# A change to a kernel

A Trainium2 kernel in raw Bass. Each change is traced through the code before it is run; then its result is given, and at the end why.

## The inputs

From the reference program:

~~~python
kernel_name = 'mk_macaron_d1_jaxref_r8_55cd96'
~~~

The reference program's inputs, by name, type and shape:

~~~text
L0_attn_x: float32 [8, 512, 128]
L0_attn_w_qkv: float32 [3072, 128]
L0_attn_w_fproj: float32 [64, 32]
L0_attn_b_fproj: float32 [64]
L0_attn_w_out: float32 [128, 1024]
L0_attn_b_out: float32 [128]
L0_ffn_gate_w: float32 [8, 128]
L0_ffn_we_gate: float32 [8, 128, 128]
L0_ffn_we_up: float32 [8, 128, 128]
L0_ffn_we_down: float32 [8, 128, 128]
L0_ffn_ws_gate: float32 [256, 128]
L0_ffn_ws_up: float32 [256, 128]
L0_ffn_ws_down: float32 [128, 256]
~~~

## The kernel

This version passes the check below. Parts that the changes do not touch are left out, as marked.

~~~python
from contextlib import ExitStack
import concourse.bass as bass
from concourse import mybir
F32 = mybir.dt.float32
F32R = mybir.dt.float32r
BF16 = mybir.dt.bfloat16
I32 = mybir.dt.int32
ALU = mybir.AluOpType
ACT = mybir.ActivationFunctionType
AX = mybir.AxisListType
P = 128
B, T, D = 8, 512, 128
TT = T // P
HEADS, DH = 16, 64
INNER = HEADS * DH
PAIRS = HEADS // 2
NF = 32
E, NSH, TOPK = 8, 2, 2
GROUPS = NSH + E
CAPACITY = -(-5 * B * T * TOPK // (4 * E))
EPS = 1e-5
QSCALE = DH ** -0.5
UNITS = 2 * TT
PARTS = 4
# ... lines 25 to 33 left out
class Steps:
    def __init__(self, eng, sem, base=0):
        self.eng, self.sem, self.base, self.n = eng, sem, base, 0
    def mark(self, ins):
        ins.then_inc(self.sem, 1)
        self.n += 1
    def wait(self):
        self.eng.wait_ge(self.sem, self.base + self.n)
# ... lines 42 to 44 left out
def macaron(nc, x, w_gate_up, w_down, gate_t, w_qk, w_v, w_out, b_out, fproj, bproj,
            rope, fourier, consts, consts_b, sel, out):
    with ExitStack() as ctx:
        def sb(name, shape, dt=F32):
            return ctx.enter_context(nc.sbuf_tensor(name, shape, dt))
        def sem(name):
            return ctx.enter_context(nc.semaphore(name))
        x_tok = sb("x_tok", [P, B, TT, D])
# ... lines 53 to 56 left out
        gate_w = sb("gate_w", [P, E])
        gate_hi = sb("gate_hi", [P, E], F32R)
        gate_lo = sb("gate_lo", [P, E], F32R)
        qk_hi = sb("qk_hi", [P, PAIRS, PARTS, P], F32R)
        qk_lo = sb("qk_lo", [P, PAIRS, PARTS, P], F32R)
        v_hi = sb("v_hi", [P, INNER], F32R)
        v_lo = sb("v_lo", [P, INNER], F32R)
        wo = sb("wo", [P, PAIRS, D])
        bo = sb("bo", [P, 1])
        rope_t = sb("rope_t", [P, 2, T])
        fenc = sb("fenc", [P, 2, T])
        ident = sb("ident", [P, P])
# ... lines 69 to 71 left out
        lower = sb("lower", [P, E, E])
        sel_b = sb("sel_b", [P, E, P], BF16)
        x_hi = sb("x_hi", [P, T], F32R)
        x_lo = sb("x_lo", [P, T], F32R)
# ... lines 76 to 85 left out
        v_all = work[:, 0:4096].rearrange("p (t n) -> p t n", t=TT)
        pt = work[:, 4096:].rearrange("p (g h k q) -> p g h k q", g=2, h=2, k=TT)
        st_qk = work[:, 0:PAIRS * PARTS * P].rearrange("p (a b n) -> p a b n", a=PAIRS, b=PARTS)
        st_v = work[:, 4096:4096 + INNER]
        st_gu = work[:, 4096 + INNER:4096 + INNER + 2 * GROUPS * P]
        prob = sb("prob", [P, NP, T])
        act_g, prod = prob[:, 0:2, :], prob[:, 2:4, :]
        comb_t = sb("comb_t", [P, T], BF16)
# ... lines 94 to 102 left out
        o_t = sb("o_t", [P, 2, T])
        q_st = sb("q_st", [P, 2, 2, T], F32R)
        k_hh = sb("k_hh", [P, 2, 2, T], F32R)
        k_ll = sb("k_ll", [P, 2, 2, T], F32R)
        hid_hi, hid_lo = k_hh[:, 0], k_ll[:, 0]
        rope_tmp = sb("rope_tmp", [P, PARTS, T])
        neg_max = sb("neg_max", [P, 2, UNITS])
        den = sb("den", [P, 2, UNITS])
        rec = sb("rec", [P, 3, UNITS])
        rec3 = sb("rec3", [P, 2, SPLIT3, 2, TT], BF16)
        rec_all = sb("rec_all", [P, T])
        st_down = work[:, 4096 + INNER + 2 * GROUPS * P:4096 + INNER + 3 * GROUPS * P]
        free = 4096 + INNER + 3 * GROUPS * P
        fourier_s, fproj_s = work[0:NF, free:free + T], work[0:NF, free + T:free + T + P]
# ... lines 117 to 122 stand in the diff
        dve_step = {ph: sem(f"dve_step_{ph}") for ph in ("setup", "f1", "att", "f2")}
        stored = sem("stored")
        q_split = sem("q_split")
        k_own_low = sem("k_own_low")
        k_far_high = sem("k_far_high")
        block = ctx.enter_context(nc.Block())
# ... lines 129 to 136 stand in the diff
                sp.dma_start(x_tok[:, b], x[b].rearrange("(t p) d -> p t d", p=P)).then_inc(in_x, 16)
            sp.dma_start(work[:, 0:PAIRS * PARTS * P], w_qk).then_inc(in_att, 16)
# ... lines 139 to 176 stand in the diff
            if n == 0:
                for t in range(TT):
                    steps.mark(nc.vector.bn_stats(stats[:, t, :], xb(t)))
            elif n == 1:
                steps.mark(nc.vector.tensor_tensor(mv[:, :, 0], even[:, :, 1], odd[:, :, 1], ALU.add))
                steps.mark(nc.vector.tensor_tensor(mv[:, :, 1], even[:, :, 1], odd[:, :, 1], ALU.subtract))
                steps.mark(nc.vector.tensor_tensor(ve[:], even[:, :, 2], odd[:, :, 2], ALU.add))
            elif n == 2:
                steps.mark(nc.vector.tensor_scalar(mean[:], mv[:, :, 0], 0.5, None, ALU.mult))
                steps.mark(nc.vector.tensor_scalar(rs[:], ve[:], 1.0 / D, EPS, ALU.mult, ALU.add))
                steps.mark(nc.vector.tensor_tensor(nt[:, 0, :], mv[:, :, 1], mv[:, :, 1], ALU.mult))
            elif n == 3:
                steps.mark(nc.vector.scalar_tensor_tensor(ve[:], nt[:, 0, :], 0.25, rs[:], ALU.mult, ALU.add))
            elif n == 4:
                steps.mark(nc.vector.tensor_scalar(rsi[:], ve[:].bitcast(I32), 1, None, ALU.logical_shift_right))
            elif n == 5:
                steps.mark(nc.vector.tensor_scalar(rs[:].bitcast(I32), rsi[:], -1, RSQRT_MAGIC, ALU.mult, ALU.add))
            elif n < LN_STAGES - 1:
                if n % 3 == 0:
                    steps.mark(nc.vector.tensor_tensor(nt[:, 0, :], ve[:], rs[:], ALU.mult))
                    steps.mark(nc.vector.tensor_scalar(nt[:, 2, :], rs[:], -0.5, None, ALU.mult))
                elif n % 3 == 1:
                    steps.mark(nc.vector.tensor_tensor(nt[:, 1, :], nt[:, 0, :], rs[:], ALU.mult))
                else:
                    steps.mark(nc.vector.scalar_tensor_tensor(rs[:], nt[:, 1, :], -3.0, nt[:, 2, :],
                                                              ALU.add, ALU.mult))
            else:
                for t in range(TT):
                    last = nc.vector.tensor_scalar(xn[:, t, :], xb(t), mean[:, t:t + 1], rs[:, t:t + 1],
                                                   ALU.subtract, ALU.mult)
# ... lines 207 to 213 left out
        def ffn(tag, last, follow=None):
            s = {n: sem(f"{tag}_{n}") for n in (
# ... lines 216 to 219 left out
            G, U, C = (bank[0], bank[1]), (bank[2], bank[3]), (bank[4], bank[5])
            Y, M = bank[6], bank[7]
            YT = C[1]
            M_log = M[:, 0:TT * E]
            M_comb = M[0:SPLIT3 * E, 0:T // 2].bitcast(BF16)
            step_sem, route_sem = dve_step[tag], sem(f"{tag}_route_step")
            x2_hi, x2_lo = q_st[:, 0], q_st[:, 1]
            hid = work[:, 4096 + INNER:4096 + INNER + NH * T].rearrange("p (n t) -> p n t", n=NH)
# ... lines 228 to 230 left out
            NORM_EARLY_AT = {5: range(0, 1), 6: range(1, 4), 7: range(4, 7), 8: range(7, 9), 9: range(9, 11)}
            NORM_AT = {0: range(11, 13), 1: range(13, 15), 2: range(15, 16)}
            ROUTE_EARLY_AT = {6: range(0, 2), 7: range(2, 5), 8: range(5, 6), 9: range(6, 8)}
            ROUTE_AT = {0: range(8, 14), 1: range(14, 20)}
            FRONT_AT, GATE_AT, LOGITS_AT, EXP_AT, POSITIONS_AT, COMBINE_AT = 4, 6, 6, 7, 2, 3
            def groups(eng, step, end):
                for k in range(OPEN):
                    step(0, k, False, True)
                with eng.Fori(0, B - 1) as b:
# ... lines 240 to 243 left out
                for k in range(OPEN, GROUPS):
                    step(B - 1, k, True, False)
                end(B)
# ... lines 247 to 250 left out
            def of_batch(ap, b):
                return ap[:, bass.ds(b & 1, 1), :].rearrange("p a t -> p (a t)")
            def pe(pe):
                def front(b):
                    pe.wait_ge(s["xn_ready"], b + 1)
                    for t in range(TT):
                        ins = nc.tensor.transpose(M[:, t * P:(t + 1) * P], xn[:, t, :], ident[:])
                    ins.then_inc(s["xt_ps"], 1)
                def gate(b):
                    pe.wait_ge(s["x_hi_ready"], b + 1)
                    pe.wait_ge(s["x_lo_ready"], b + 1)
                    for n, (w, a) in enumerate(((gate_hi, x2_hi), (gate_hi, x2_lo), (gate_lo, x2_hi))):
                        ins = nc.tensor.matmul(M[0:E, :], w[:], of_batch(a, b), start=(n == 0), stop=(n == 2))
                    ins.then_inc(s["logits_t"], 1)
                def turn_logits(b):
                    pe.wait_ge(s["logits_copied"], b + 1)
                    for t in range(TT):
                        ins = nc.tensor.transpose(M[:, t * P:(t + 1) * P], log_t[:, t * P:(t + 1) * P], ident[:])
                    ins.then_inc(s["logits"], 1)
# ... lines 270 to 308 left out
                def project(b, k, before):
# ... lines 310 to 312 left out
                    for n, (w, a) in enumerate(((down_hi, hid_hi), (down_lo, hid_hi), (down_hi, hid_lo))):
                        ins = nc.tensor.matmul(Y[:], w[:, k, :], a[:, k % 2, :], start=(k == 0 and n == 0),
                                               stop=(k == GROUPS - 1 and n == 2))
                    ins.then_inc(s["y_ps"], 1)
                def transpose_y(b):
                    pe.wait_ge(s["y_copied"], b)
                    pe.wait_ge(s["hidden"], b * E)
                    for t in range(TT):
                        ins = nc.tensor.transpose(YT[:, t * P:(t + 1) * P], y_f[:, t * P:(t + 1) * P], ident[:])
                    ins.then_inc(s["yt_ps"], 1)
                def between(b, k, before, more):
                    if k == GATE_AT and more:
                        gate(b + 1)
# ... lines 326 to 333 left out
                def step(b, k, before, more):
# ... lines 335 to 339 left out
                    if follow and not more:
                        follow["tensor"](pe, k)
                    if more:
                        if k == FRONT_AT:
                            front(b + 1)
                        if k == LOGITS_AT:
                            turn_logits(b + 1)
                def end(b):
                    weights(b - 1, GROUPS - 2)
                    weights(b - 1, GROUPS - 1)
                    for k in range(LAG_Y):
# ... lines 351 to 364 stand in the diff
                    act.wait_ge(s["xt_ps"], b + 1)
                    nc.scalar.activation(of_batch(x2_hi, b), M[:], ACT.Copy).then_inc(s["x_hi_ready"], 1)
                def copy_logits(b):
                    act.wait_ge(s["logits_t"], b + 1)
                    nc.scalar.activation(log_t, M[:], ACT.Copy).then_inc(s["logits_copied"], 1)
                def exponentials(b):
                    act.wait_ge(s["shifted"], b + 1)
                    nc.scalar.activation(route[:, 1], route[:, 0], ACT.Exp).then_inc(s["exps"], 1)
# ... lines 373 to 377 left out
                def hidden_high(b, k, before):
# ... lines 379 to 384 left out
                    nc.scalar.activation(hid_hi[:, k % 2, :], hid[:, k % NH, :], ACT.Copy)\
                      .then_inc(s["hid_hi_ready"], 1)
                def copy_y(b):
                    act.wait_ge(s["y_ps"], b * GROUPS)
                    nc.scalar.activation(y_f, Y[:], ACT.Copy, scale=0.5).then_inc(s["y_copied"], 1)
                def step(b, k, before, more):
                    silu(b, k, before)
                    if more:
                        if k == FRONT_AT:
                            x_high(b + 1)
                        if k == EXP_AT:
                            exponentials(b + 1)
                    if before or k >= 2:
                        hidden_high(*behind(b, k, 2), before)
                    if k == 2 and before:
# ... lines 400 to 405 stand in the diff
                    hidden_high(b - 1, GROUPS - 2, True)
# ... lines 407 to 412 stand in the diff
                    act.wait_ge(q_split, B * PAIRS)
                    act.wait_ge(k_own_low, B * PAIRS)
                    act.wait_ge(k_far_high, B * PAIRS)
                groups(act, step, end)
            def dve(dve):
                big, small_t = (lambda n: route[:, n]), (lambda n: small[:, n, :])
                per_e = lambda ap: ap.unsqueeze(2).broadcast_to([P, TT, E])
                logits = M[:].rearrange("p (t c) -> p t c", t=TT)[:, :, 0:E]
                before_it = M_log.rearrange("p (t e) -> p t e", e=E)
                def x_low(b):
                    dve.wait_ge(s["x_hi_ready"], b + 1)
                    nc.vector.tensor_tensor(of_batch(x2_lo, b), M[:], of_batch(x2_hi, b),
                                            ALU.subtract).then_inc(s["x_lo_ready"], 1)
                def route_stage(n, b):
# ... lines 427 to 431 left out
                    elif n == 1:
                        tt(big(0), logits, per_e(small_t(0)), ALU.subtract).then_inc(s["shifted"], 1)
# ... lines 434 to 438 left out
                    elif n == 4:
                        routed.mark(tt(big(2), big(1), per_e(small_t(2)), ALU.mult))
# ... lines 441 to 445 left out
                    elif n == 6:
                        routed.mark(tt(pair_ge[:], pair_ge[:], lower[:].unsqueeze(1).broadcast_to([P, TT, E, E]),
                                      ALU.mult))
# ... lines 449 to 454 left out
                    elif n == 10:
                        dve.wait_ge(s["masks"], b + 1)
                        routed.mark(tt(big(4), big(2), mask_b[:], ALU.mult))
# ... lines 458 to 465 left out
                    elif n == 14:
                        routed.mark(tt(big(5), big(4), per_e(small_t(5)), ALU.mult))
                    elif n == 15:
                        dve.wait_ge(s["pos"], b + 1)
                        routed.mark(nc.vector.scalar_tensor_tensor(big(6), before_it, float(CAPACITY), big(5),
                                                                  ALU.is_lt, ALU.mult))
# ... lines 472 to 475 left out
                    elif n == 17:
                        routed.mark(tt(big(7), big(6), comb3[:, :, 0, :], ALU.subtract))
                    elif n == 18:
                        routed.mark(nc.vector.tensor_copy(comb3[:, :, 1, :], big(7)))
                    else:
                        tt(comb3[:, :, 2, :], big(7), comb3[:, :, 1, :], ALU.subtract).then_inc(s["comb_parts"], 1)
# ... lines 482 to 486 left out
                def gated(b, k, before):
# ... lines 488 to 496 left out
                    nc.vector.tensor_tensor(dst, act_g[:, k % 2, :], U[k % 2][:],
                                            ALU.mult).then_inc(s["gated"], 1)
                def weighted(b, k):
# ... lines 500 to 503 left out
                    nc.vector.tensor_tensor(hid[:, k % NH, :], prod[:, k % 2, :], C[k % 2][:],
                                            ALU.mult).then_inc(s["hidden"], 1)
                def residual(b):
                    dve.wait_ge(s["yt_ps"], b)
                    xb = x_tok[:, bass.ds(b - 1, 1), :, :].rearrange("p a t d -> p (a t d)")
                    nc.vector.tensor_tensor(xb, YT[:], xb, ALU.add).then_inc(s["x_done"], 1)
                    dve.wait_ge(s["x_done"], b)
                def norm_and_route(norms, b_norm, routes, b_route):
                    for n in range(max(len(norms), len(routes))):
                        if n < len(routes):
                            route_stage(routes[n], b_route)
                        if n < len(norms):
                            ins = norm_stage(steps, norms[n], x_tile(b_norm & (B - 1)))
                            if ins is not None:
                                ins.then_inc(s["xn_ready"], 1)
                def step(b, k, before, more):
                    if k == 3 and before:
                        residual(b)
                    gated(b, k, before)
                    if k == 0 and before:
# ... lines 524 to 529 stand in the diff
                        norm_and_route(NORM_EARLY_AT.get(k, ()), b + 2, ROUTE_EARLY_AT.get(k, ()), b + 1)
# ... lines 531 to 536 stand in the diff
                    weighted(b - 1, GROUPS - 1)
                    residual(b)
                steps, routed = Steps(dve, step_sem), Steps(dve, route_sem)
                routed.mark(nc.vector.memset(count[:], 0.0))
                routed.mark(nc.vector.memset(count_b[:], 0.0))
# ... lines 542 to 556 stand in the diff
                first, first_routed = steps.n, routed.n
                with dve.Fori(0, B - 1) as b:
                    steps = Steps(dve, step_sem, b * LN_STEPS + first)
                    routed = Steps(dve, route_sem, b * ROUTE_STEPS + first_routed)
                    for k in range(OPEN, GROUPS):
                        step(b, k, True, True)
                    for k in range(OPEN):
                        step(b + 1, k, True, True)
                    assert (steps.n, routed.n) == (LN_STEPS, ROUTE_STEPS), (steps.n, routed.n)
                for k in range(OPEN, GROUPS):
                    step(B - 1, k, True, False)
                end(B)
            def pool(pool):
                def hidden_low(b, k, before):
# ... lines 571 to 573 left out
                    nc.gpsimd.tensor_tensor(hid_lo[:, k % 2, :], hid[:, k % NH, :], hid_hi[:, k % 2, :],
                                            ALU.subtract).then_inc(s["hid_lo_ready"], 1)
                for k in range(2):
                    hidden_low(0, k, False)
                with pool.Fori(0, B - 1) as b:
# ... lines 579 to 582 left out
                for k in range(2, GROUPS):
                    hidden_low(B - 1, k, True)
            def sync(sp):
                if last:
                    with sp.Fori(0, B) as b:
                        sp.wait_ge(s["x_done"], b + 1)
                        sp.dma_start(out[bass.ds(b, 1)].rearrange("a (t p) d -> p (a t) d", p=P),
                                     x_tok[:, bass.ds(b, 1)].rearrange("p a t d -> p (a t) d")).then_inc(stored, 16)
                    sp.wait_ge(stored, 16 * B)
            early_steps = []
            def early_norm(dve, n):
                if n == 0:
                    early_steps.append(Steps(dve, step_sem))
                ins = norm_stage(early_steps[0], n, lambda t: x_tok[:, 0, t, :])
                if ins is not None:
                    ins.then_inc(s["xn_ready"], 1)
            return dict(tensor=pe, scalar=act, vector=dve, gpsimd=pool, sync=sync, early_norm=early_norm, x_done=s["x_done"])
        def attention():
            s = {n: sem(f"att_{n}") for n in (
# ... lines 602 to 605 left out
            S, PT = (bank[0], bank[1]), (bank[2], bank[3])
            O, R, J, Y = bank[4], bank[5], bank[6], bank[7]
            R_t = R[0:SPLIT3 * UNITS, 0:P // 2].bitcast(BF16)
            y_end = prob[:, 0, :]
            rec_t = comb_t[:, 0:P]
            step_sem, pool_step = dve_step["att"], sem("pool_step")
            ORDER = (2, 3, 0, 1)
            OWN = (slice(0, DH), slice(DH, P))
# ... lines 614 to 619 stand in the diff
            OPEN_AT = 4
            OPEN = 3
            FRONT_PAIR, FRONT_UNIT = PAIRS - 2, 4
            NORM_AT = [(j, u) for j in range(OPEN, FRONT_PAIR) for u in (1, 3, 5, 6, 7)] + [(FRONT_PAIR, 1)]
# ... lines 624 to 631 stand in the diff
                if k == EARLY_FRONT:
                    pe.wait_ge(s["xn_ready"], 1)
# ... lines 634 to 649 stand in the diff
            def early_dve(dve, k):
                if k == OPEN_AT:
                    early_steps.append(Steps(dve, step_sem))
                for n in EARLY_NORM.get(k, ()):
# ... lines 654 to 669 stand in the diff
            def pairs(eng, pair, end):
                for j in range(OPEN):
                    pair(0, j, min(j, 2), True)
                with eng.Fori(0, B - 1) as b:
                    for j in range(OPEN, PAIRS):
                        pair(b, j, 2, True)
                    for j in range(OPEN):
                        pair(b + 1, j, 2, True)
                for j in range(OPEN, PAIRS):
                    pair(B - 1, j, 2, False)
                end(B - 1)
            def unit_of(b, j, u):
                return b * (PAIRS * UNITS) + (j * UNITS + u)
            def pe(pe):
                def front(b):
                    pe.wait_ge(s["xn_ready"], b + 1)
                    for t in range(TT):
                        ins = nc.tensor.transpose(J[:, t * P:(t + 1) * P], xn[:, t, :], ident[:])
                    ins.then_inc(s["xt_ps"], 1)
                def roped(b, j, i):
                    pe.wait_ge(s["roped"], b * (PAIRS * PARTS) + (j * PARTS + i + 1))
                def project(b, j, i):
                    if i >= 2:
                        roped(b, j, i - 2)
                    for n, (w, a) in enumerate(((qk_hi, x_hi), (qk_lo, x_hi), (qk_hi, x_lo))):
# ... lines 695 to 707 stand in the diff
                    if u == 0:
                        pe.wait_ge(q_split, b * PAIRS + (j + 1))
                        pe.wait_ge(k_own_low, b * PAIRS + (j + 1))
                        pe.wait_ge(k_far_high, b * PAIRS + (j + 1))
                    if not first or u >= 2:
                        pe.wait_ge(s["probs"], unit_of(b, j, u - 1))
                    for i, k in enumerate((k_hh, k_ll)):
                        ins = nc.tensor.matmul(S[u % 2][:], q_st[:, j % 2, h, qt * P:(qt + 1) * P],
                                               k[:, j % 2, h, :], start=(i == 0), stop=(i == 1))
                    ins.then_inc(s["scores"], 1)
                def transposes(b, j, u, first=False):
# ... lines 719 to 721 left out
                    for k in range(TT):
                        ins = nc.tensor.transpose(PT[u % 2][:, k * P:(k + 1) * P],
                                                  prob[:, u % NP, k * P:(k + 1) * P], ident[:])
                    ins.then_inc(s["pt_ps"], 1)
                def apply_v(b, j, k, first=False):
# ... lines 727 to 730 left out
                    for h in range(2):
                        n = 2 * (j % PAIRS) + h
                        ins = nc.tensor.matmul(O[h * DH:(h + 1) * DH, :], v_all[:, k, n * DH:(n + 1) * DH],
# ... lines 734 to 747 left out
                def project_out(b, j):
                    pe.wait_ge(s["o_ready"], b * PAIRS + (j + 1))
                    j = j % PAIRS
                    nc.tensor.matmul(Y[:], wo[:, j, :], o_t[:, j % 2, :], start=(j == 0),
                                     stop=(j == PAIRS - 1)).then_inc(s["y_ps"], 1)
                def transpose_y(b, y):
                    pe.wait_ge(s["y_copied"], b)
                    for t in range(TT):
                        ins = nc.tensor.transpose(Y[:, t * P:(t + 1) * P], y[:, t * P:(t + 1) * P], ident[:])
                    ins.then_inc(s["yt_ps"], 1)
                def pair(b, j, before, more):
                    nxt = more or j < PAIRS - 1
                    batch_before = not (isinstance(b, int) and b == 0)
                    for u in range(UNITS):
# ... lines 762 to 771 left out
                        if (j, u) == (FRONT_PAIR, FRONT_UNIT) and more:
                            roped(b, j + 1, 2)
                            front(b + 1)
                        if j in V_PAIR and u in V_AT and (more or j != PAIRS - 1):
                            if u == V_AT[0]:
                                roped(b, j + 1, 2)
                            values(b + 1 if j == PAIRS - 1 else b, V_PAIR[j], V_AT.index(u))
# ... lines 779 to 805 left out
                    reciprocals(b, j)
                    project_out(b, j)
                    transpose_y(b + 1, y_end)
                pe.wait_ge(w_lo_ready, W_ALL)
                pe.wait_ge(s["x_lo_ready"], 1)
                for i in range(PARTS):
                    if i == 1:
                        pe.wait_ge(ffn1["x_done"], B)
# ... lines 814 to 828 stand in the diff
                    if not first or u >= NP:
                        act.wait_ge(s["pt_ps"], unit_of(b, j, u + 1 - NP))
                    nc.scalar.activation(prob[:, u % NP, :], S[u % 2][:], ACT.Exp,
                                         bias=neg_max[:, j % 2, u:u + 1],
                                         accum_out=den[:, j % 2, u:u + 1]).then_inc(s["probs"], 1)
                def move(b, j, u):
                    h, qt = divmod(u, TT)
                    act.wait_ge(s["pt_ps"], unit_of(b, j, u + 1))
                    nc.scalar.activation(pt[:, j % 2, h, :, qt * P:(qt + 1) * P],
                                         PT[u % 2][:].rearrange("p (k q) -> p k q", q=P),
                                         ACT.Copy).then_inc(s["pt_ready"], 1)
                def far_high(b, j):
                    act.wait_ge(s["added"], b * (2 * PAIRS) + (2 * j + 1))
                    for h in range(2):
                        ins = nc.scalar.activation(k_hh[FAR[h], j % 2, h, :], rope_tmp[OWN[h], 2, :], ACT.Copy)
                    ins.then_inc(k_far_high, 1)
                def copy_reciprocals(b, j):
                    act.wait_ge(s["rec_t_ps"], b * PAIRS + (j + 1))
                    nc.scalar.activation(rec_t[0:SPLIT3 * UNITS, :], R_t, ACT.Copy).then_inc(s["rec_t_ready"], 1)
                def spread_reciprocals(b, j, before):
# ... lines 849 to 851 left out
                    nc.scalar.activation(rec_all[:], R[:], ACT.Copy).then_inc(s["rec_copied"], 1)
                def copy_y(b, to):
                    act.wait_ge(s["y_ps"], b * PAIRS)
                    nc.scalar.activation(to, Y[:], ACT.Identity, bias=bo[:, 0:1]).then_inc(s["y_copied"], 1)
                def pair(b, j, before, more):
                    nxt = more or j < PAIRS - 1
                    batch_before = not (isinstance(b, int) and b == 0)
                    for u in range(UNITS):
                        exponentials(b, j, u, before == 0)
                        if j in V_PAIR and u in V_AT and (more or j != PAIRS - 1):
                            values(b + 1 if j == PAIRS - 1 else b, V_PAIR[j], V_AT.index(u))
# ... lines 863 to 875 left out
                            copy_y(b, y_t)
                def end(b):
                    j = PAIRS - 1
                    for u in range(UNITS - LAG, UNITS):
                        move(b, j, u)
                    copy_reciprocals(b, j)
                    spread_reciprocals(b, j, 2)
                    copy_y(b + 1, y_end)
# ... lines 884 to 890 stand in the diff
                    dve.wait_ge(s["x_hi_ready"], b + 1)
                    nc.vector.tensor_tensor(x_lo[:], J[:], x_hi[:], ALU.subtract).then_inc(s["x_lo_ready"], 1)
                def rope_part(b, j, i):
                    dve.wait_ge(s["qk_ps"], b * (PAIRS * PARTS) + (j * PARTS + i + 1))
                    nc.vector.tensor_tensor(rope_tmp[:, ORDER[i], :], PART_BANK[i][:], rope_t[:, ORDER[i] % 2, :],
                                            ALU.mult).then_inc(s["roped"], 1)
                def k_own_high(b, j):
                    dve.wait_ge(s["added"], b * (2 * PAIRS) + (2 * j + 1))
# ... lines 899 to 901 left out
                def k_far_low(b, j):
                    dve.wait_ge(s["own_high"], b * PAIRS + (j + 1))
                    for h in range(2):
                        steps.mark(nc.vector.tensor_tensor(k_ll[FAR[h], j % 2, h, :], rope_tmp[OWN[h], 2, :],
                                                           k_hh[OWN[h], j % 2, h, :], ALU.subtract))
# ... lines 907 to 910 left out
                def q_low(b, j):
                    steps.wait()
                    for h in range(2):
                        ins = nc.vector.tensor_tensor(q_st[FAR[h], j % 2, h, :], rope_tmp[OWN[h], 0, :],
                                                      q_st[OWN[h], j % 2, h, :], ALU.subtract)
# ... lines 916 to 920 left out
                def reciprocals(b, j, n):
# ... lines 922 to 928 left out
                    elif n == 2:
                        steps.mark(nc.vector.tensor_tensor(rec[:, 1, :], rec[:, 0, :], parts[0], ALU.subtract))
                    elif n == 3:
                        steps.mark(nc.vector.tensor_copy(parts[1], rec[:, 1, :]))
                    else:
                        nc.vector.tensor_tensor(parts[2], rec[:, 1, :], parts[1],
                                                ALU.subtract).then_inc(s["rec_ready"], 1)
                def normalise(b, j):
                    dve.wait_ge(s["o_ps"], b * PAIRS + (j + 1))
                    dve.wait_ge(s["rec_copied"], b * PAIRS + (j + 1))
                    nc.vector.tensor_tensor(o_t[:, j % 2, :], O[:], rec_all[:], ALU.mult).then_inc(s["o_ready"], 1)
                def residual(b):
                    dve.wait_ge(s["yt_ps"], b)
                    which = slice(b - 1, b) if isinstance(b, int) else bass.ds(b - 1, 1)
                    xb = x_tok[:, which, :, :].rearrange("p a t d -> p (a t d)")
                    nc.vector.tensor_tensor(xb, Y[:], xb, ALU.add).then_inc(s["x_done"], 1)
                    dve.wait_ge(s["x_done"], b)
                def pair(b, j, before, more):
                    nxt = more or j < PAIRS - 1
                    batch_before = not (isinstance(b, int) and b == 0)
                    for u in range(UNITS):
# ... lines 950 to 960 left out
                        if (j, u) == (FRONT_PAIR, FRONT_UNIT) and more:
                            x_low(b + 1)
                        if j == 2 and u == 2 and batch_before:
                            residual(b)
                        if more and (j, u) in NORM_AT:
                            ins = norm_stage(steps, NORM_AT.index((j, u)), x_tile(b + 1))
                            if ins is not None:
# ... lines 968 to 979 left out
                dve.wait_ge(w_lo_ready, W_ALL)
# ... lines 981 to 986 left out
                for j in range(OPEN):
                    pair(0, j, min(j, 2), True)
                first = steps.n
                per = LN_STEPS + (REC_STEPS - 1 + 4) * PAIRS
                with dve.Fori(0, B - 1) as b:
                    steps = Steps(dve, step_sem, b * per + first)
                    for j in range(OPEN, PAIRS):
                        pair(b, j, 2, True)
                    for j in range(OPEN):
                        pair(b + 1, j, 2, True)
                    assert steps.n == per, (steps.n, per)
                steps = Steps(dve, step_sem, (B - 1) * per + first)
                for j in range(OPEN, PAIRS):
                    pair(B - 1, j, 2, False)
                end(B - 1)
            def pool(pool):
                def rotate(g, parity):
# ... lines 1004 to 1006 left out
                    steps.link(nc.gpsimd.tensor_tensor(tmp(3), tmp(3), fenc[:, 1, :], ALU.add))
                    nc.gpsimd.tensor_tensor(tmp(2), tmp(2), tmp(3), ALU.add).then_inc(s["added"], 1)
                    pool.wait_ge(s["roped"], g * PARTS + PARTS)
                    steps.link(nc.gpsimd.tensor_tensor(tmp(1), tmp(1), fenc[:, 0, :], ALU.add))
                    nc.gpsimd.tensor_tensor(tmp(0), tmp(0), tmp(1), ALU.add).then_inc(s["added"], 1)
                    pool.wait_ge(s["added"], g * 2 + 2)
                    pool.wait_ge(s["own_high"], g + 1)
                    steps.link(nc.gpsimd.tensor_tensor(k_ll[OWN[0], parity, 0, :], tmp(2)[OWN[0]],
                                                       k_hh[OWN[0], parity, 0, :], ALU.subtract))
                    nc.gpsimd.tensor_tensor(k_ll[OWN[1], parity, 1, :], tmp(2)[OWN[1]],
                                            k_hh[OWN[1], parity, 1, :], ALU.subtract).then_inc(k_own_low, 1)
                    pool.wait_ge(k_own_low, g + 1)
                pool.wait_ge(fenc_ready, 2)
                with pool.Fori(0, B * PAIRS // 2) as two:
# ... lines 1021 to 1027 stand in the diff
        ffn1, ffn2 = ffn("f1", False, follow=att["early"]), ffn("f2", True)
        @block.sync
        def _(sp):
            setup_sync(sp)
            ffn2["sync"](sp)
        @block.scalar
        def _(act):
            setup_act(act)
            ffn1["scalar"](act)
# ... lines 1037 to 1055 left out
def kernel(L0_attn_x, L0_attn_w_qkv, L0_attn_w_fproj, L0_attn_b_fproj, L0_attn_w_out, L0_attn_b_out,
# ... lines 1057 to 1064 left out
    half = DH // 2
    turned = np.r_[2 * np.arange(half) + 1, 2 * np.arange(half)]
    qk = np.stack([wqkv[0], wqkv[0][:, turned], wqkv[1], wqkv[1][:, turned]])
    qk = qk.reshape(PARTS, PAIRS, P, D).transpose(3, 1, 0, 2)
    gate = np.concatenate([a(L0_ffn_ws_gate).reshape(NSH, P, D), a(L0_ffn_we_gate)])
# ... lines 1070 to 1072 left out
    fproj = a(L0_attn_w_fproj).T
    freqs = np.float32(10000.0) ** (-np.arange(0, DH, 2, dtype=np.float32) / np.float32(DH))
    pos = np.arange(T, dtype=np.float32)
    angles = (pos[:, None] * freqs[None, :]).astype(np.float32).astype(np.float64)
    cos = np.repeat(np.cos(angles), 2, axis=1).T
    sin = np.repeat(np.sin(angles), 2, axis=1).T * np.where(np.arange(DH) < half, -1.0, 1.0)[:, None]
# ... lines 1079 to 1082 left out
    fourier = np.concatenate([np.sin(fa), np.cos(fa)]).astype(np.float32)
    ident = np.eye(P, dtype=np.float32)
    lower = np.zeros((P, P), np.float32)
    lower[:, :E * E] = (np.arange(E)[None, :] < np.arange(E)[:, None]).reshape(-1)
    before = np.triu(np.ones((P, P), np.float32), 1)
# ... lines 1088 to 1091 left out
    arrays = {
        "x": a(L0_attn_x),
        "w_gate_up": np.concatenate([gate, up]).transpose(2, 0, 1).reshape(P, -1),
        "w_down": np.concatenate([ws_down, we_down], axis=1).reshape(P, -1),
        "gate_t": a(L0_ffn_gate_w).T,
        "w_qk": qk.reshape(P, -1),
        "w_v": wqkv[2].reshape(INNER, D).T,
        "w_out": a(L0_attn_w_out).reshape(D, PAIRS, P).transpose(2, 1, 0).reshape(P, -1),
        "b_out": a(L0_attn_b_out)[:, None],
        "fproj": np.concatenate([fproj, fproj], axis=1),
        "bproj": np.concatenate([a(L0_attn_b_fproj)] * 2)[:, None],
        "rope": rope.reshape(P, -1),
        "fourier": fourier,
        "consts": np.stack([ident, lower]),
        "consts_b": np.stack([before, ident]).astype(bf),
# ... lines 1107 to 1114 left out
    out = nc.dram_tensor("out", (B, T, D), F32, kind="ExternalOutput").ap()
# ... lines 1116 to 1118 left out
~~~

## The check

Each version is built for the chip and then run in the instruction-level simulator with its race detector on. The run must end, and the outputs must be finite and agree with the reference within bounds. A version can fail by a data race, a semaphore race, a deadlock, NaN or inf, wrong values, a read of memory that it has not written, or a refusal by the build. The simulator fills memory that was never written with NaN and refuses most reads of bytes that still belong to an earlier tile.

## Change 1, to the kernel above

~~~diff
--- before.py
+++ after.py
@@ -117,6 +117,7 @@
         bproj_s = sb("bproj_s", [P, 1])
         bank = [ctx.enter_context(nc.psum_tensor(f"bank{i}", [P, T], F32)) for i in range(8)]
         in_x, in_ffn, in_att, in_small = sem("in_x"), sem("in_ffn"), sem("in_att"), sem("in_small")
+        in_first, in_fourier = sem("in_first"), sem("in_fourier")
         consts_ready = sem("consts_ready")
         w_hi_ready, w_lo_ready = sem("w_hi_ready"), sem("w_lo_ready")
         fenc_ps, fenc_ready = sem("fenc_ps"), sem("fenc_ready")
@@ -129,8 +130,6 @@
         progs = {e: [] for e in ("sync", "scalar", "vector", "tensor", "gpsimd")}
         def setup_sync(sp):
             sp.dma_start(x_tok[:, 0], x[0].rearrange("(t p) d -> p t d", p=P)).then_inc(in_x, 16)
-            sp.dma_start(gate_w[:], gate_t).then_inc(in_small, 16)
-            sp.dma_start(ident[:], consts[0]).then_inc(in_small, 16)
             sp.dma_start(st_gu, w_gate_up).then_inc(in_ffn, 16)
             sp.dma_start(st_down, w_down).then_inc(in_ffn, 16)
             for b in range(1, B):
@@ -139,38 +138,45 @@
             sp.dma_start(st_v, w_v).then_inc(in_att, 16)
             sp.dma_start(wo[:].rearrange("p g d -> p (g d)"), w_out).then_inc(in_att, 16)
         def setup_act(act):
+            act.dma_start(ident[:], consts[0]).then_inc(in_first, 16)
+            act.dma_start(gate_w[:], gate_t).then_inc(in_first, 16)
+            act.dma_start(fourier_s, fourier).then_inc(in_fourier, 16)
+            act.dma_start(fproj_s, fproj).then_inc(in_fourier, 16)
+            act.dma_start(bproj_s[:], bproj).then_inc(in_fourier, 16)
             act.dma_start(before_b[:], consts_b[0]).then_inc(in_small, 16)
             act.dma_start(ident_b[:], consts_b[1]).then_inc(in_small, 16)
+            act.dma_start(lower[:].rearrange("p a b -> p (a b)"), consts[1][:, 0:E * E]).then_inc(in_small, 16)
             act.dma_start(sel_b[:].rearrange("p e m -> p (e m)"), sel).then_inc(in_small, 16)
-            act.dma_start(lower[:].rearrange("p a b -> p (a b)"), consts[1][:, 0:E * E]).then_inc(in_small, 16)
             act.dma_start(rope_t[:].rearrange("p a t -> p (a t)"), rope).then_inc(in_small, 16)
-            act.dma_start(fourier_s, fourier).then_inc(in_small, 16)
-            act.dma_start(fproj_s, fproj).then_inc(in_small, 16)
-            act.dma_start(bproj_s[:], bproj).then_inc(in_small, 16)
             act.dma_start(bo[:], b_out).then_inc(in_small, 16)
-            act.wait_ge(in_small, 11 * 16)
+            act.wait_ge(in_first, 32)
             nc.scalar.activation(gate_hi[:], gate_w[:], ACT.Copy).then_inc(w_hi_ready, 1)
+            act.wait_ge(in_fourier, 48)
+            act.wait_ge(fenc_ps, 1)
+            nc.scalar.activation(fenc[:, 1, :], bank[6][:], ACT.Identity, bias=bproj_s[:, 0:1]).then_inc(fenc_ready, 1)
+            act.wait_ge(fenc_ready, 1)
+            nc.scalar.activation(fenc[:, 0, :], fenc[:, 1, :], ACT.Copy, scale=QSCALE).then_inc(fenc_ready, 1)
+        def ffn_weights_high(act):
             act.wait_ge(in_ffn, 32)
             nc.scalar.activation(gu_hi[:].rearrange("p g n -> p (g n)"), st_gu, ACT.Copy).then_inc(w_hi_ready, 1)
             nc.scalar.activation(down_hi[:].rearrange("p g n -> p (g n)"), st_down, ACT.Copy).then_inc(w_hi_ready, 1)
-            act.wait_ge(fenc_ps, 1)
-            nc.scalar.activation(fenc[:, 1, :], bank[7][:], ACT.Identity, bias=bproj_s[:, 0:1]).then_inc(fenc_ready, 1)
-            act.wait_ge(fenc_ready, 1)
-            nc.scalar.activation(fenc[:, 0, :], fenc[:, 1, :], ACT.Copy, scale=QSCALE).then_inc(fenc_ready, 1)
         def setup_dve(dve):
             nc.vector.memset(ones_b[:], 1.0).then_inc(consts_ready, 1)
             nc.vector.memset(comb_t[:], 0.0).then_inc(consts_ready, 1)
+        def gate_low(dve):
             dve.wait_ge(w_hi_ready, 1)
             nc.vector.tensor_tensor(gate_lo[:], gate_w[:], gate_hi[:], ALU.subtract).then_inc(w_lo_ready, 1)
+        def gate_up_low(dve):
             dve.wait_ge(w_hi_ready, 2)
             nc.vector.tensor_tensor(gu_lo[:].rearrange("p g n -> p (g n)"), st_gu,
                                     gu_hi[:].rearrange("p g n -> p (g n)"), ALU.subtract).then_inc(w_lo_ready, 1)
+        def down_low(dve):
             dve.wait_ge(w_hi_ready, 3)
             nc.vector.tensor_tensor(down_lo[:].rearrange("p g n -> p (g n)"), st_down,
                                     down_hi[:].rearrange("p g n -> p (g n)"), ALU.subtract).then_inc(w_lo_ready, 1)
         def setup_pe(pe):
-            pe.wait_ge(in_small, 11 * 16)
-            nc.tensor.matmul(bank[7][:], fproj_s, fourier_s, start=True, stop=True).then_inc(fenc_ps, 1)
+            pe.wait_ge(in_fourier, 48)
+            nc.tensor.matmul(bank[6][:], fproj_s, fourier_s, start=True, stop=True).then_inc(fenc_ps, 1)
         def norm_stage(steps, n, xb):
             even, odd = stats[:, :, 0:3], stats[:, :, 3:6]
             steps.wait()
@@ -351,14 +357,20 @@
                         project(*behind(b, k, LAG_Y), True)
                     transpose_y(b)
                 if tag == "f1":
-                    pe.wait_ge(fenc_ready, 1)
+                    pe.wait_ge(in_first, 32)
+                    front(0)
+                    pe.wait_ge(w_lo_ready, 1)
+                    gate(0)
+                    turn_logits(0)
+                    pe.wait_ge(in_small, 16 * 6)
                     pe.wait_ge(consts_ready, 2)
                     pe.wait_ge(w_lo_ready, 3)
+                    pe.wait_ge(fenc_ready, 1)
                 else:
                     pe.wait_ge(att["x_done"], B)
-                front(0)
-                gate(0)
-                turn_logits(0)
+                    front(0)
+                    gate(0)
+                    turn_logits(0)
                 groups(pe, step, end)
             def act(act):
                 def x_high(b):
@@ -400,6 +412,8 @@
                         copy_y(b)
                     if more and k == GATE_AT - 1:
                         copy_logits(b + 1)
+                    if follow and k == follow["fill_at"]:
+                        follow["high"](act, b)
                     if follow and not more:
                         follow["scalar"](act, k)
                 def end(b):
@@ -407,6 +421,8 @@
                     hidden_high(b - 1, GROUPS - 1, True)
                     copy_y(b)
                 x_high(0)
+                if tag == "f1":
+                    ffn_weights_high(act)
                 copy_logits(0)
                 exponentials(0)
                 if tag == "f2":
@@ -524,6 +540,11 @@
                         weighted(b - 1, GROUPS - 1)
                     if k - 1 >= NSH:
                         weighted(b, k - 1)
+                    if k == 0 and not before:
+                        if tag == "f1":
+                            dve.wait_ge(in_x, 16 * B)
+                        for early in NORM_EARLY_AT:
+                            norm_and_route(NORM_EARLY_AT[early], 1, (), 0)
                     if more:
                         if k == FRONT_AT:
                             x_low(b + 1)
@@ -531,6 +552,8 @@
                         norm_and_route(NORM_AT.get(k, ()), b + 1, ROUTE_AT.get(k, ()), b)
                     if k == COMBINE_AT - 1:
                         combine_ready(b, before)
+                    if follow and k == follow["fill_at"]:
+                        follow["low"](dve, b)
                     if follow and not more:
                         follow["vector"](dve, k)
                 def end(b):
@@ -542,15 +565,20 @@
                 if tag == "f1":
                     dve.wait_ge(in_x, 16)
                     layer_norm(steps, lambda t: x_tok[:, 0, t, :]).then_inc(s["xn_ready"], 1)
+                    gate_low(dve)
+                    x_low(0)
+                    gate_up_low(dve)
+                    route_stage(0, 0)
+                    route_stage(1, 0)
+                    down_low(dve)
+                    dve.wait_ge(in_small, 16 * 6)
+                    dve.wait_ge(w_lo_ready, 3)
                 else:
                     steps.n = LN_STEPS
-                x_low(0)
-                if tag == "f1":
-                    dve.wait_ge(in_x, 16 * B)
-                    dve.wait_ge(w_lo_ready, 3)
-                for k in NORM_EARLY_AT:
-                    norm_and_route(NORM_EARLY_AT[k], 1, (), 0)
-                for k in ROUTE_EARLY_AT:
+                    x_low(0)
+                    route_stage(0, 0)
+                    route_stage(1, 0)
+                for k in (7, 8, 9):
                     norm_and_route((), 1, ROUTE_EARLY_AT[k], 0)
                 for k in range(OPEN):
                     step(0, k, False, True)
@@ -614,6 +642,7 @@
             FAR = (slice(DH, P), slice(0, DH))
             PARTS_AT = {0: (0,), 1: (1,), 2: (2, 3)}
             PART_BANK = (J, R, J, R)
+            V_BANK = (Y, O, PT[0], PT[1])
             PV_AT = {3: 0, 4: 1, 5: 2, 7: 3}
             V_AT = (3, 4, 5, 6)
             V_PAIR = {PAIRS - 1: 0, 2: 1}
@@ -624,8 +653,8 @@
             REC_STEPS = 5
             nothing = lambda b, j: None
             W_ALL = 3 + PAIRS + 2
-            CHUNKS = {4 + i: ((2 * i, 2 * i + 1) if 2 * i < PAIRS + 2 else ()) for i in range(6)}
-            EARLY_NORM = {4: range(0, 6), 5: range(6, 11), 6: range(11, 15), 7: range(15, 16)}
+            FILL_AT = 5
+            EARLY_NORM = {4: range(0, 4), 5: range(4, 7), 6: range(7, 11), 7: range(11, 16)}
             EARLY_FRONT = 8
             early_steps = []
             def early_pe(pe, k):
@@ -634,16 +663,22 @@
                     for t in range(TT):
                         ins = nc.tensor.transpose(Y[:, t * P:(t + 1) * P], xn[:, t, :], ident[:])
                     ins.then_inc(s["xt_ps"], 1)
+            def qk_high(act, b):
+                act.wait_ge(in_att, 48)
+                pair = bass.ds(b, 1)
+                nc.scalar.activation(qk_hi[:, pair, 2:4], st_qk[:, pair, 2:4], ACT.Copy)
+                nc.scalar.activation(qk_hi[:, pair, 0:2], st_qk[:, pair, 0:2], ACT.Copy,
+                                     scale=QSCALE).then_inc(w_hi_ready, 1)
+            def qk_low(dve, b):
+                dve.wait_ge(w_hi_ready, b + 4)
+                pair = bass.ds(b, 1)
+                nc.vector.tensor_tensor(qk_lo[:, pair, 2:4], st_qk[:, pair, 2:4], qk_hi[:, pair, 2:4], ALU.subtract)
+                nc.vector.scalar_tensor_tensor(qk_lo[:, pair, 0:2], st_qk[:, pair, 0:2], QSCALE,
+                                               qk_hi[:, pair, 0:2], ALU.mult, ALU.subtract).then_inc(w_lo_ready, 1)
             def early_act(act, k):
-                act.wait_ge(in_att, 48)
-                for c in CHUNKS[k]:
-                    if c < PAIRS:
-                        nc.scalar.activation(qk_hi[:, c, 2:4], st_qk[:, c, 2:4], ACT.Copy).then_inc(w_hi_ready, 1)
-                        nc.scalar.activation(qk_hi[:, c, 0:2], st_qk[:, c, 0:2], ACT.Copy,
-                                             scale=QSCALE).then_inc(w_hi_ready, 1)
-                    else:
-                        cols = slice((c - PAIRS) * T, (c - PAIRS + 1) * T)
-                        nc.scalar.activation(v_hi[:, cols], st_v[:, cols], ACT.Copy).then_inc(w_hi_ready, 2)
+                if k in (FILL_AT + 1, FILL_AT + 2):
+                    cols = slice((k - FILL_AT - 1) * T, (k - FILL_AT) * T)
+                    nc.scalar.activation(v_hi[:, cols], st_v[:, cols], ACT.Copy).then_inc(w_hi_ready, 1)
                 if k == EARLY_FRONT:
                     act.wait_ge(s["xt_ps"], 1)
                     nc.scalar.activation(x_hi[:], Y[:], ACT.Copy).then_inc(s["x_hi_ready"], 1)
@@ -654,16 +689,11 @@
                     ins = norm_stage(early_steps[0], n, lambda t: x_tok[:, 0, t, :])
                     if ins is not None:
                         ins.then_inc(s["xn_ready"], 1)
-                for c in CHUNKS[k]:
-                    dve.wait_ge(w_hi_ready, 3 + 2 * (c + 1))
-                    if c < PAIRS:
-                        nc.vector.tensor_tensor(qk_lo[:, c, 2:4], st_qk[:, c, 2:4], qk_hi[:, c, 2:4], ALU.subtract)
-                        nc.vector.scalar_tensor_tensor(qk_lo[:, c, 0:2], st_qk[:, c, 0:2], QSCALE, qk_hi[:, c, 0:2],
-                                                       ALU.mult, ALU.subtract).then_inc(w_lo_ready, 1)
-                    else:
-                        cols = slice((c - PAIRS) * T, (c - PAIRS + 1) * T)
-                        nc.vector.tensor_tensor(v_lo[:, cols], st_v[:, cols], v_hi[:, cols],
-                                                ALU.subtract).then_inc(w_lo_ready, 1)
+                if k in (FILL_AT + 1, FILL_AT + 2):
+                    cols = slice((k - FILL_AT - 1) * T, (k - FILL_AT) * T)
+                    dve.wait_ge(w_hi_ready, 3 + PAIRS + k - FILL_AT)
+                    nc.vector.tensor_tensor(v_lo[:, cols], st_v[:, cols], v_hi[:, cols],
+                                            ALU.subtract).then_inc(w_lo_ready, 1)
                 if k == EARLY_FRONT:
                     dve.wait_ge(s["x_hi_ready"], 1)
                     nc.vector.tensor_tensor(x_lo[:], Y[:], x_hi[:], ALU.subtract).then_inc(s["x_lo_ready"], 1)
@@ -695,13 +725,13 @@
                         ins = nc.tensor.matmul(PART_BANK[i][:], w[:, j % PAIRS, ORDER[i], :], a[:],
                                                start=(n == 0), stop=(n == 2))
                     ins.then_inc(s["qk_ps"], 1)
-                def values(b, half, t):
-                    if t:
+                def values(b, half, t, to=J):
+                    if t and to is J:
                         pe.wait_ge(s["v_ready"], b * (2 * TT) + (half * TT + t))
                     cols = slice(half * T, (half + 1) * T)
                     tok = slice(t * P, (t + 1) * P)
                     for n, (a, w) in enumerate(((x_hi, v_hi), (x_lo, v_hi), (x_hi, v_lo))):
-                        ins = nc.tensor.matmul(J[:], a[:, tok], w[:, cols], start=(n == 0), stop=(n == 2))
+                        ins = nc.tensor.matmul(to[:], a[:, tok], w[:, cols], start=(n == 0), stop=(n == 2))
                     ins.then_inc(s["v_ps"], 1)
                 def scores(b, j, u, first):
                     h, qt = divmod(u, TT)
@@ -814,15 +844,15 @@
                     project(0, 0, i)
                 roped(0, 0, 2)
                 for t in range(TT):
-                    values(0, 0, t)
+                    values(0, 0, t, V_BANK[t])
                 pairs(pe, pair, end)
             def act(act):
                 def x_high(b):
                     act.wait_ge(s["xt_ps"], b + 1)
                     nc.scalar.activation(x_hi[:], J[:], ACT.Copy).then_inc(s["x_hi_ready"], 1)
-                def values(b, half, t):
+                def values(b, half, t, of=J):
                     act.wait_ge(s["v_ps"], b * (2 * TT) + (half * TT + t + 1))
-                    nc.scalar.activation(v_all[:, t, half * T:(half + 1) * T], J[:], ACT.Copy)\
+                    nc.scalar.activation(v_all[:, t, half * T:(half + 1) * T], of[:], ACT.Copy)\
                       .then_inc(s["v_ready"], 1)
                 def exponentials(b, j, u, first):
                     act.wait_ge(s["maxes"], unit_of(b, j, u + 1))
@@ -884,7 +914,7 @@
                 act.wait_ge(w_lo_ready, W_ALL)
                 far_high(0, 0)
                 for t in range(TT):
-                    values(0, 0, t)
+                    values(0, 0, t, V_BANK[t])
                 pairs(act, pair, end)
             def dve(dve):
                 def x_low(b):
@@ -1021,7 +1051,8 @@
                     rotate(two * 2, 0)
                     rotate(two * 2 + 1, 1)
             return dict(tensor=pe, scalar=act, vector=dve, gpsimd=pool, x_done=s["x_done"],
-                        early=dict(tensor=early_pe, scalar=early_act, vector=early_dve))
+                        early=dict(tensor=early_pe, scalar=early_act, vector=early_dve, fill_at=FILL_AT,
+                                   high=qk_high, low=qk_low))
         def x_tile(b):
             return lambda t: x_tok[:, bass.ds(b, 1), t, :].rearrange("p a d -> p (a d)")
         att = attention()
~~~

### Trace

1. Hunks in order.
- New semaphores `in_first`, `in_fourier`.
- `setup_sync` loses the `gate_w` and `ident` loads. `setup_act` issues them on `in_first`, the Fourier trio on `in_fourier`, six others on `in_small`.
- The Fourier matmul moves from `bank[7]` to `bank[6]`; `ffn_weights_high`, `gate_low`, `gate_up_low`, `down_low` become helpers.
- f1's PE prologue runs `front(0)`, `gate(0)`, `turn_logits(0)` before most setup waits.
- ACT and DVE steps get `follow["high"]`/`["low"]` at k == 5; batch 1's early norm moves into step(0,0).
- The DVE prologue interleaves weight splits with route stages 0 and 1.
- Attention: `V_BANK`, `FILL_AT`, new `EARLY_NORM`, `qk_high`/`qk_low`, earlier `v_hi`/`v_lo`, and first values into four banks.

2. DMA counts. `in_first`: two loads, 32. `in_fourier`: `fourier_s`, `fproj_s`, `bproj_s`, 48. `in_small`: `before_b`, `ident_b`, `lower`, `sel_b`, `rope_t`, `bo`, 96 = `16 * 6`. Every wait asks for the full total, which the Trainium skill's DMA page requires before data counts as landed. `in_x` keeps its wait for 16 with its later loads on the same SP queue; the diff does not change that order among the x loads.

3. Who lost a wait? ACT no longer waits `in_small`. Its one reader of that group is `bias=bo[:, 0:1]` in attention's `copy_y`, long after PE and DVE both waited 96 and handed ACT semaphores (`y_ps`). `bproj_s` is covered by `act.wait_ge(in_fourier, 48)`. DVE reads `lower` in route stage 6, after its own `dve.wait_ge(in_small, 16 * 6)`; stages 0 and 1 as printed use `logits` and `small_t(0)`. `gate_w` in `gate_low` follows `w_hi_ready` 1, raised after `in_first`. `ident` in `front(0)` follows `pe.wait_ge(in_first, 32)`.

4. Does `bank[6]` clash? It is ffn's `Y`. PE writes it once for Fourier, and ACT reads it before raising `fenc_ready` to 1. PE waits `fenc_ready` 1 before `groups`, hence before any `project`. Meanwhile `front(0)` writes `M`, bank 7. Separate banks, so no collision.

5. Prologue cycle, walked by hand.
- ACT: gate_hi (w_hi 1), fenc after `fenc_ps`, `x_high(0)` on xt_ps 1, gu_hi and down_hi (w_hi 2, 3), `copy_logits(0)` on logits_t 1, `exponentials(0)` on shifted 1.
- DVE: norm 0 (xn_ready 1), gate_low (w_lo 1), `x_low(0)`, gate_up_low on w_hi 2, stages 0 and 1 (shifted 1), down_low on w_hi 3, waits, stages 2 to 7.
- PE: Fourier, front on xn_ready 1, gate on w_lo 1 and x_lo 1, turn on logits_copied 1.

Each wait points to something issued earlier in this walk. The order on `M` is front, x_high, x_low, gate, copy_logits, turn, each link by semaphore. No cycle.

6. Could `copy_logits(0)` now overwrite staging still to be read by `gate_up_low` or `down_low`? The home of `log_t` is among lines left out, so nothing can be claimed about overlap with `st_gu` or `st_down`. For `hid`, whose base is that of `st_gu`, the printed code does show an answer: DVE passes `dve.wait_ge(w_lo_ready, 3)` before the first `gated`, so all staged reads are complete.

7. Norm for batch 1. step(0,0) runs gated, then stages 0 to 10, then `NORM_AT[0]` stages 11 and 12; k = 1 runs 13 and 14, and k = 2 runs 15. Order and totals match the assertion and `first`. `k == 0 and not before` holds only for batch 0. f1 waits `in_x` 128 before reading `x_tok[:, 1]`. The last stage overwrites `xn` after `x_low(0)` had implied `front(0)` finished. Route stages 0 to 1 plus keys 7, 8, 9 give 0 to 7, as needed.

8. Fill counts. Batches 0 to 7 each run k == 5 once, and PAIRS is 8. ACT raises `w_hi_ready` to b+4: 4 at b = 0, 7 at b = 3, 11 at b = 7; DVE waits `b + 4`. Its first activation carries no increment, but ScalarE is strict FIFO per the skill's PSUM page, so the second's increment follows it. v at k = 6 and 7 gives 12 and 13; DVE waits `3 + PAIRS + k - FILL_AT` = 12 and 13. `w_lo_ready` ends at 3+8+2 = 13 = `W_ALL`. `in_att` 48 is awaited before `st_qk` and, earlier on ACT, before `st_v`. The targets qk_hi and qk_lo are separate tensors that f1 does not read.

9. New deadlock at k = 5? ACT first meets `copy_logits(b + 1)`, which needs PE's `gate(b + 1)` at k = 6; DVE waits in `qk_low` for ACT's later `qk_high`. Work that DVE holds back is step 6 onward, opening with `gated(b, 6)`, whose operand `act_g` comes from ACT's silu of step 6, itself behind the same `copy_logits`. So the block withholds nothing that could have run earlier. `x_low(b + 1)` was at k = 4. At b = 7 there is no `copy_logits`. That closes it.

10. Operand forms. `qk_lo[:, pair, 2:4]` is [P,1,2,128], every operand alike, 4-byte SBUF. `tensor_tensor` with three free dims already occurs in `pair_ge`. Whether `scalar_tensor_tensor` accepts a unit third dim with register offsets the Trainium skill does not say; the run of 2×128 is contiguous, so it can be folded. This remains a small build risk.

11. `EARLY_NORM` covers 0–3, 4–6, 7–10, 11–15: all 16 stages before `EARLY_FRONT` = 8.

12. `V_BANK` = banks 7, 4, 2, 3. Prior readers: bank 7 held early x^T, read by x_hi then x_lo; PE waited `x_lo_ready` 1. Banks 2, 3, 4 are ffn U and C; `pe.wait_ge(ffn1["x_done"], B)` at i == 1 follows DVE's last `weighted`. Writers and readers agree per t, and `v_ps` counts 1 to 4 match. Dropping the `v_ready` waits is harmless between distinct banks.

13. Later writers: `transposes` into PT consumes `prob` made by ACT's `exponentials`, issued after ACT's four value copies on a FIFO engine. O needs `pt_ready` (ACT `move`). Y needs `o_ready`, which needs `rec_copied` from ACT. The guards in `transposes` and `apply_v` are partly left out, but their data come from ACT after the copies. J's last reader, rope part 2, is closed by `roped(0, 0, 2)`. The writes to `v_all` over `st_qk` follow `act.wait_ge(w_lo_ready, W_ALL)`.

14. Weighing: no printed line fails. The riskiest new access is the first values into banks 2, 3 and 4, closed by `pe.wait_ge(ffn1["x_done"], B)`. Remaining doubts are the unseen home of `log_t` (a race) and the extra dim in `qk_low` (a refusal). The forecast is a pass.

Verdict before the run: it passes the check (chance of passing: 77 in 100).

### Result

The version failed with a semaphore race.

~~~text
SemaphoreRace: DVE (I-1565) waits for semaphore $100 in_x >= 16, which can be met by SP (I-52) (incremented it to 16) and also by SP (I-56) (incremented it to 48): on hardware the wait may pass after either.
~~~

## Trying a fix

The message says that DVE's wait for `in_x` >= 16 can be met by SP's I-52, which took the count to 16, or by SP's I-56, which took it to 48. The wait is `dve.wait_ge(in_x, 16)` before `layer_norm`, which reads `x_tok[:, 0]`. Counting 16 per load, 16 is batch 0's and 48 is the third x load. All x loads share `in_x`, and one SP queue does not make them complete in order. The change removed the `gate_w` and `ident` loads between them, which likely exposed this. Step 2 relied on the unchanged order of the loads. A repair can order the later increments after batch 0's. An SP wait before the loop does so, keeps every total, and leaves both FFN loads ahead. The other printed load waits ask for full totals.

~~~diff
--- before.py
+++ after.py
@@ -133,4 +133,5 @@
             sp.dma_start(st_gu, w_gate_up).then_inc(in_ffn, 16)
             sp.dma_start(st_down, w_down).then_inc(in_ffn, 16)
+            sp.wait_ge(in_x, 16)
             for b in range(1, B):
                 sp.dma_start(x_tok[:, b], x[b].rearrange("(t p) d -> p t d", p=P)).then_inc(in_x, 16)
~~~

SP issues batch 1 and later only once `in_x` has reached 16, so each increment that DVE's wait did not count follows the one it counted. SP waits only for a load it has already issued, so no cycle arises, and `16 * B` still holds. The risk is a fault that the first one hid: `log_t` has an unseen home and is now written before the staging reads end. That lowers the chance, but a pass is expected. Chance of passing: 81 in 100.

The patched version passed the check.

The race is gone and no second fault showed in the run, which was not on a chip. The patch cures: increments from batch 1 on follow the counted one. It gives up those loads, and `w_qk` and the rest on SP, being issued while `x[0]` is in flight. `dve.wait_ge(in_x, 16 * B)` before the norm would also cure, but the norm would then wait for all eight x loads. That the removed loads "likely exposed this" was not tested.

## Why change 1 failed

Unless waits ahead of it already show that its count is reached, a DMA's increment that a wait did not count is safe only when it is ordered after the wait or after the increments that the wait counted. That rule fits the run: the SP wait supplies the second order. The Trainium skill's DMA page gives the ground: two DMAs in flight that share a semaphore can fill a partial count between them, and completion is not FIFO per issuing engine.

The same wait passed before. Likely the cover was not the two removed loads alone: the old `setup_dve` waited for `w_hi_ready` 2 and 3 ahead of the norm, and ACT raised those after `in_ffn` 32. Those weight loads sit on SP behind `x[0]`. The change puts those waits behind the norm. The lines that call `setup_dve` are left out, and how the checker orders one queue's completions is not printed, so this account of the old cover is inferred.

On a chip. The page reports stale partitions on trn2 for this pattern, so the norm could read `x_tok[:, 0]` before it lands (not run here).

The trace in hindsight. Step 2 went wrong. It said "Every wait asks for the full total" and then excused the exception: "`in_x` keeps its wait for 16 with its later loads on the same SP queue". A wait for 16 out of 8 × 16 = 128 is partial, and the page that the step cited denies completion order by queue. The step also looked only at the order of the loads, not at the waits ahead of the wait.

Step 3, headed "Who lost a wait?", listed `in_small`, `bproj_s`, `lower`, `gate_w` and `ident`, but never asked which waits had stood ahead of the norm. Step 5 walked "norm 0" first without noticing that its place before `gate_up_low` and `down_low` was new. The counts in steps 7, 8 and 11 hold on recount. Step 14's claim that no printed line fails falls with step 2.

To carry over. For a partial-count wait on a semaphore shared by several DMAs in flight, check that each increment that the wait does not count is ordered after the wait or after the increments that it counts, or that waits ahead of it already show its count reached. Check again when a change moves other waits that stood ahead of it. Queue order does not settle it.
